# A change to a kernel

A Trainium2 kernel in raw Bass for eight cores. Each change is traced through the code before it is run; then its result is given, and at the end why.

## The inputs

From the reference program:

~~~python
kernel_name = 'mk_prb_d1_jaxref_2048_74f4a0'
def setup_inputs(seed: int = 0):
    np.random.seed(seed)
    _w = jnp.asarray
    def _L0_attn_setup():
        import jax, jax.numpy as jnp
        import numpy as np
        EPS = 1.1920929e-07
        def _rms(x):
            return x * jax.lax.rsqrt(jnp.mean(x * x, axis=-1, keepdims=True) + EPS)
        key = jax.random.key(seed)
        k0, k1, k2, k3 = jax.random.split(key, 4)
        B, S, D, DFF = (4, 2048, 2048, 8192)
        x = jax.random.normal(k0, (B, S, D), dtype=jnp.float32)
        w_qkv = jax.random.normal(k1, (3 * D, D), dtype=jnp.float32) * 0.02
        w_swiglu = jax.random.normal(k2, (2 * DFF, D), dtype=jnp.float32) * 0.02
        w_out = jax.random.normal(k3, (D, DFF), dtype=jnp.float32) * 0.02
        return {'x': x, 'w_qkv': w_qkv, 'w_swiglu': w_swiglu, 'w_out': w_out}
    _L0_attn_in = _L0_attn_setup()
    def _L0_ffn_setup():
        import jax, jax.numpy as jnp
        import numpy as np
        HIDDEN = 2048
        INTER = 8192
        SCALE = 64.0
        def fwht(x):
            orig_shape = x.shape
            n = orig_shape[-1]
            x = x.reshape(-1, n)
            h = 1
            while h < n:
                x = x.reshape(-1, n // (2 * h), 2, h)
                a, b = (x[:, :, 0, :], x[:, :, 1, :])
                x = jnp.stack([a + b, a - b], axis=2).reshape(-1, n)
                h *= 2
            return (x / jnp.sqrt(jnp.asarray(n, x.dtype))).reshape(orig_shape)
        key = jax.random.key(seed)
        ks = jax.random.split(key, 8)
        inp = jax.random.normal(ks[0], (4, 2048, HIDDEN), dtype=jnp.float32)
        SU_ug = jnp.where(jax.random.bernoulli(ks[1], 0.5, (HIDDEN,)), 1.0, -1.0).astype(jnp.float32)
        SU_dp = jnp.where(jax.random.bernoulli(ks[2], 0.5, (INTER,)), 1.0, -1.0).astype(jnp.float32)
        Wscale_ug = jax.random.uniform(ks[3], (2 * INTER,), jnp.float32, 0.5, 1.5)
        Wscale_dp = jax.random.uniform(ks[4], (HIDDEN,), jnp.float32, 0.5, 1.5)
        W_up = jax.random.normal(ks[5], (INTER, HIDDEN), dtype=jnp.float32) * 0.02
        W_gate = jax.random.normal(ks[6], (INTER, HIDDEN), dtype=jnp.float32) * 0.02
        W_down = jax.random.normal(ks[7], (HIDDEN, INTER), dtype=jnp.float32) * 0.02
        return {'input': inp, 'SU_ug': SU_ug, 'SU_dp': SU_dp, 'Wscale_ug': Wscale_ug, 'Wscale_dp': Wscale_dp, 'W_up': W_up, 'W_gate': W_gate, 'W_down': W_down}
    _L0_ffn_in = _L0_ffn_setup()
    _d = {
        "L0_attn_x": _L0_attn_in["x"],
        "L0_attn_w_qkv": _L0_attn_in["w_qkv"],
        "L0_attn_w_swiglu": _L0_attn_in["w_swiglu"],
        "L0_attn_w_out": _L0_attn_in["w_out"],
        "L0_ffn_SU_ug": _L0_ffn_in["SU_ug"],
        "L0_ffn_SU_dp": _L0_ffn_in["SU_dp"],
        "L0_ffn_Wscale_ug": _L0_ffn_in["Wscale_ug"],
        "L0_ffn_Wscale_dp": _L0_ffn_in["Wscale_dp"],
        "L0_ffn_W_up": _L0_ffn_in["W_up"],
        "L0_ffn_W_gate": _L0_ffn_in["W_gate"],
        "L0_ffn_W_down": _L0_ffn_in["W_down"],
    }
    _x0 = _d["L0_attn_x"]
    _d["L0_attn_x"] = jax.random.normal(jax.random.fold_in(jax.random.key(seed), 1), (2, 8192, 2048), dtype=_x0.dtype)
    del _x0
    return _d
~~~

## The kernel

This version passes the check below. Parts that the changes do not touch are left out, as marked.

~~~python
import numpy as np
import ml_dtypes
import concourse.bass as bass
import concourse.mybir as mybir
from contextlib import ExitStack
from concourse.bass_utils import run_bass_kernel_spmd
F32 = mybir.dt.float32
BF16 = mybir.dt.bfloat16
AF = mybir.ActivationFunctionType
ALU = mybir.AluOpType
D = 2048
T = 2048
NT = 4
TTK = 512
KCH = 16
NB = 48
NO = 16
EPS_RMS = 1.1920929e-07
EPS_LN = 1e-5
C1 = float(1.0 / (64.0 * np.sqrt(2048.0)))
C2 = float(1.0 / (64.0 * np.sqrt(8192.0)))
KB = 1024
def _had(n):
    h = np.array([[1.0]], np.float32)
    while h.shape[0] < n:
        h = np.block([[h, h], [h, -h]])
    return h
class Prog:
    def __init__(self, nc, es):
        self.nc = nc
        self.es = es
        ap = lambda *a, **k: nc.dram_tensor(*a, **k).ap()
        inp, mid = "ExternalInput", "Internal"
# ... lines 34 to 46 left out
        self.wscdp2 = ap("wscdp2", [128, 16], F32, kind=inp)
        self.su_dp2 = ap("su_dp2", [128, 64], F32, kind=inp)
        self.h128in = ap("h128in", [128, 128], BF16, kind=inp)
        self.out_fm = ap("out_fm", [D, T], F32, kind="ExternalOutput")
        self.mrow_sp = ap("mrow_sp", [NB, 128], F32, kind=mid)
        self.rows_sp = ap("rows_sp", [5, T], F32, kind=mid)
        self.xq_sp = ap("xq_sp", [NT, 128, KCH, TTK], BF16, kind=mid)
        self.r_sp = ap("r_sp", [NT, 128, KCH * TTK], BF16, kind=mid)
        self.y_sp = ap("y_sp", [NT, 128, KCH * TTK], BF16, kind=mid)
# ... lines 56 to 58 left out
        self.wdm_sp = ap("wdm_sp", [16, 128, 64 * 128], F32, kind=mid)
        self.wdh_sp = ap("wdh_sp", [16, 128, 64 * 128], BF16, kind=mid)
        sb = lambda *a: es.enter_context(nc.sbuf_tensor(*a))
# ... lines 62 to 73 left out
        self.bank = [es.enter_context(nc.psum_tensor(f"bank{i}", [128, TTK], F32)) for i in range(8)]
    def place(self, name, off, shape, dt):
        return self.nc.alloc_sbuf_tensor_at(name, shape, dt, offset=self.base + int(off))
    def at(self, name, kb, shape, dt):
        return self.place(name, (128 + kb) * KB, shape, dt)
    def sem(self, name):
        return self.es.enter_context(self.nc.semaphore(name))
    def sems(self, name, n):
        return [self.sem(f"{name}{i}") for i in range(n)]
    def w0(self, kc, c0, n):
        return self.big[:, kc * 2048 + c0:kc * 2048 + c0 + n]
    def w1(self, kc, c0, n):
        return self.big[:, 32768 + kc * 2048 + c0:32768 + kc * 2048 + c0 + n]
class Foreign:
    def __init__(self, g):
        self.g = g
        s = g.sem
        self.c_in = g.sems("f_c_in", 8)
        self.c_dv = s("f_c_dv")
        self.w_in = g.sems("f_w_in", 8)
        self.fm_in, self.tm_in = g.sems("f_fm_in", 5), g.sems("f_tm_in", 2)
        self.st_dv, self.sm_ac = s("f_st_dv"), s("f_sm_ac")
        self.mr_st, self.mb_in = s("f_mr_st"), s("f_mb_in")
        self.cen_dv = s("f_cen_dv")
        self.k_pe, self.sq_ac, self.sg_ac, self.e_ac = s("f_k_pe"), s("f_sq_ac"), s("f_sg_ac"), s("f_e_ac")
        self.v_pe, self.v_dv, self.a_dv, self.aw_dv = s("f_v_pe"), s("f_v_dv"), s("f_a_dv"), s("f_aw_dv")
        self.otm_in, self.ofm_in = s("o_tm_in"), s("o_fm_in")
        self.os_dv, self.os_ac, self.ov_dv = s("o_os_dv"), s("o_os_ac"), s("o_ov_dv")
        self.orow_st, self.obc_in = s("o_row_st"), s("o_bc_in")
        self.oxq_dv, self.oxq_st = s("o_xq_dv"), s("o_xq_st")
        self.rx_in, self.rx_dv, self.rx_st = g.sems("o_rx_in", 2), s("o_rx_dv"), g.sems("o_rx_st", 2)
        at = g.at
        self.xt = [at(f"f_xt{i}", 4 * i, [128, D], BF16) for i in range(2)]
        self.bco = at("f_bco", 8, [128, 512], F32)
        self.ot = [at(f"f_ot{i}", 10 + 2 * i, [128, TTK], F32) for i in range(2)]
        self.mbc = [at(f"f_mbc{i}", 14 + 0.5 * i, [128, 128], F32) for i in range(3)]
        self.acc_w = at("f_acc_w", 16, [128, D], F32)
        self.acc_kv = at("f_acc_kv", 24, [128, D], F32)
        self.xc = [at(f"f_xc{i}", 32 + 4 * i, [128, D], BF16) for i in range(5)]
# ... lines 113 to 118 left out
        self.os = at("f_os", 73.5, [128, 16], F32)
# ... lines 120 to 123 left out
        self.sudp = at("f_sudp", 74.75, [128, 64], F32)
        self.ps_k = g.bank[0:4]
        self.ps_v = g.bank[4:6]
    def sm(self, b, k, n=1):
        c = 16 * (b % 4) + k
        return self.smt[:, c:c + n]
    @staticmethod
    def own_first(b):
        return (b - 3) // 2 if b >= 3 and b % 2 == 1 and (b - 3) // 2 < NO else None
    @staticmethod
    def own_second(b):
        return (b - 4) // 2 if b >= 4 and b % 2 == 0 and (b - 4) // 2 < NO else None
# ... lines 136 to 176 left out
                q.dma_start(out=self.xo[:, :], in_=g.xo_fm[o]).then_inc(self.ofm_in, 16)
    def sync(self, s):
        g = self.g
        def mean_row(b):
            s.wait_ge(self.st_dv, 4 * b + 2)
            s.dma_start(out=g.mrow_sp[b:b + 1, :].rearrange("r t -> t r"),
                        in_=self.sm(b, 0)).then_inc(self.mr_st, 16)
            s.wait_ge(self.mr_st, 16 * (b + 1))
            if b >= 3:
                s.wait_ge(self.cen_dv, b - 2)
            s.dma_start(out=self.mbc[b % 3][:, :],
                        in_=g.mrow_sp[b].partition_broadcast(128)).then_inc(self.mb_in, 16)
        def rx_load(o, i):
            n = 4 * o + i
            if n >= 2:
                s.wait_ge(self.rx_st[n % 2], 16 * (n // 2))
            s.dma_start(out=self.rx[n % 2][:, :], in_=g.xo_fm[o][:, 512 * i:512 * i + 512]
                        ).then_inc(self.rx_in[n % 2], 16)
        mean_row(0)
        mean_row(1)
        s.dma_start(out=g.h128sb[:, :], in_=g.h128in[:, :]).then_inc(self.c_in[0], 16)
        s.dma_start(out=g.cmsk[:, :], in_=g.cmask[:, :]).then_inc(self.c_in[1], 16)
        s.dma_start(out=self.sudp[:, :], in_=g.su_dp2[:, :]).then_inc(self.c_in[2], 16)
        s.dma_start(out=g.suug[:, :], in_=g.su_ug2[:, :]).then_inc(self.c_in[3], 16)
        s.dma_start(out=self.tu[:, :], in_=g.wscu2[:, :]).then_inc(self.c_in[4], 16)
        s.dma_start(out=self.tg[:, :], in_=g.wscg2[:, :]).then_inc(self.c_in[5], 16)
        s.dma_start(out=self.td[:, :], in_=g.wscdp2[:, :]).then_inc(self.c_in[6], 16)
        for b in range(NB):
            if b + 2 < NB:
                mean_row(b + 2)
            o = self.own_first(b)
            if o is not None:
                rx_load(o, 0)
                rx_load(o, 1)
                s.wait_ge(self.ov_dv, 4 * (o + 1))
                s.dma_start(out=g.rows_sp[:, 128 * o:128 * o + 128].rearrange("r t -> t r"),
                            in_=self.os[:, 6:11], allow_slow_non_contiguous=True).then_inc(self.orow_st, 16)
                s.wait_ge(self.orow_st, 16 * (o + 1))
                s.dma_start(out=self.bco[:, :].rearrange("p (r t) -> p r t", r=4),
                            in_=g.rows_sp[0:4, 128 * o:128 * o + 128].partition_broadcast(128)
                            ).then_inc(self.obc_in, 16)
            o = self.own_second(b)
            if o is not None:
                s.wait_ge(self.oxq_dv, 8 * (o + 1))
                s.dma_start(out=g.xq_sp[o // 4][:, :, 128 * (o % 4):128 * (o % 4) + 128],
                            in_=self.xo[:, :].rearrange("p (k t) -> p k t", k=KCH)
                            ).then_inc(self.oxq_st, 16)
                for i in range(4):
                    n = 4 * o + i
                    s.wait_ge(self.rx_dv, 2 * (n + 1))
                    s.dma_start(out=g.res_sp[4 * i:4 * i + 4, :, 128 * o:128 * o + 128].rearrange(
                        "c p t -> p c t"),
                        in_=self.rx[n % 2][:, :].rearrange("p (c t) -> p c t", c=4)
                        ).then_inc(self.rx_st[n % 2], 16)
                    if i < 2:
                        rx_load(o, i + 2)
    def tensor(self, pe):
        g = self.g
        def keys(b):
            pe.wait_ge(self.cen_dv, b + 1)
            for c in range(4):
                if b == 0:
                    pe.wait_ge(self.w_in[c], 16)
                else:
                    pe.wait_ge(self.e_ac, 4 * (b - 1) + c + 1)
                for kc in range(KCH):
                    m = pe.matmul(self.ps_k[c][:, :], self.xc[b % 5][:, 128 * kc:128 * kc + 128],
                                  g.w0(kc, 512 * c, 512), start=(kc == 0), stop=(kc == KCH - 1))
                m.then_inc(self.k_pe, 1)
        def values(b):
            for c in range(4):
                n = 4 * b + c
                if b == 0:
                    pe.wait_ge(self.w_in[4 + c], 16)
                if n >= 2:
                    pe.wait_ge(self.v_dv, n - 1)
                for kc in range(KCH):
                    m = pe.matmul(self.ps_v[n % 2][:, :], self.xc[b % 5][:, 128 * kc:128 * kc + 128],
                                  g.w1(kc, 512 * c, 512), start=(kc == 0), stop=(kc == KCH - 1))
                m.then_inc(self.v_pe, 1)
        for b in range(NB):
            keys(b)
            if b >= 1:
                values(b - 1)
        values(NB - 1)
    def scalar(self, s):
        g = self.g
        def scale(b):
            s.wait_ge(self.st_dv, 4 * b + 3)
            s.activation(self.sm(b, 4), self.sm(b, 2), AF.Ln).then_inc(self.sm_ac, 1)
            s.wait_ge(self.sm_ac, 2 * b + 1)
            s.activation(self.sm(b, 5), self.sm(b, 4), AF.Exp, scale=-0.5).then_inc(self.sm_ac, 1)
        def own_scale(o):
            a = 5 * o
            s.wait_ge(self.os_dv, 4 * (o + 1))
            if o >= 1:
                s.wait_ge(self.orow_st, 16 * o)
            s.activation(self.os[:, 4:5], self.os[:, 2:3], AF.Ln).then_inc(self.os_ac, 1)
            s.activation(self.os[:, 5:6], self.os[:, 3:4], AF.Ln).then_inc(self.os_ac, 1)
            s.wait_ge(self.os_ac, a + 2)
            s.activation(self.os[:, 6:7], self.os[:, 4:5], AF.Exp, scale=-0.5).then_inc(self.os_ac, 1)
            s.activation(self.os[:, 11:12], self.os[:, 5:6], AF.Exp, scale=-0.5).then_inc(self.os_ac, 1)
            s.activation(self.os[:, 12:13], self.os[:, 4:5], AF.Exp, scale=0.5).then_inc(self.os_ac, 1)
        def square(b, c):
            s.wait_ge(self.k_pe, 4 * b + c + 1)
            if b or c:
                s.wait_ge(self.sq_ac, 4 * b + c)
            s.activation(self.junk[:, :], self.ps_k[c][:, :], AF.Square,
                         accum_out=self.sm(b, 6 + c)).then_inc(self.sq_ac, 1)
        scale(0)
        scale(1)
        for b in range(NB):
            square(b, 0)
            square(b, 1)
            if b + 2 < NB:
                scale(b + 2)
            square(b, 2)
            o = self.own_first(b)
            if o is not None:
                own_scale(o)
            square(b, 3)
            s.wait_ge(self.sq_ac, 4 * (b + 1))
            s.activation(self.junk[:, 0:4], self.sm(b, 6, 4), AF.Copy,
                         accum_out=self.sm(b, 10)).then_inc(self.sg_ac, 1)
            s.wait_ge(self.sg_ac, 3 * b + 1)
            s.activation(self.sm(b, 11), self.sm(b, 10), AF.Ln, scale=1.0 / D,
                         bias=self.sm(b, 3)).then_inc(self.sg_ac, 1)
            s.wait_ge(self.sg_ac, 3 * b + 2)
            s.activation(self.sm(b, 12), self.sm(b, 11), AF.Exp, scale=-0.5).then_inc(self.sg_ac, 1)
            s.wait_ge(self.sg_ac, 3 * b + 3)
            if b == 0:
                s.wait_ge(self.c_in[1], 16)
            if b >= 3:
                s.wait_ge(self.v_dv, 4 * (b - 2))
                s.wait_ge(self.aw_dv, b - 2)
            for c in range(4):
                s.activation(self.w[b % 3][:, 512 * c:512 * c + 512], self.ps_k[c][:, :], AF.Exp,
                             scale=self.sm(b, 12), bias=g.cmsk[:, b // 16:b // 16 + 1]
                             ).then_inc(self.e_ac, 1)
    def vector(self, v):
        g = self.g
        def stats(b):
            v.wait_ge(self.tm_in[b % 2], 16 * (b // 2 + 1))
            for c in range(4):
                m = v.bn_stats(self.bn[:, 6 * c:6 * c + 6], self.xt[b % 2][:, 512 * c:512 * c + 512])
            m.then_inc(self.st_dv, 1)
            v.wait_ge(self.st_dv, 4 * b + 1)
            if b >= 4:
                v.wait_ge(self.mr_st, 16 * (b - 3))
            v.bn_aggr(self.sm(b, 0, 2), self.bn[:, 0:24]).then_inc(self.st_dv, 1)
            v.wait_ge(self.st_dv, 4 * b + 2)
            v.tensor_scalar(self.sm(b, 2), self.sm(b, 1), 1.0 + EPS_RMS, EPS_RMS * EPS_LN,
                            ALU.mult, ALU.add).then_inc(self.st_dv, 1)
            v.wait_ge(self.st_dv, 4 * b + 3)
            v.tensor_single_scalar(self.sm(b, 3), self.sm(b, 2), EPS_RMS, ALU.mult
                                   ).then_inc(self.st_dv, 1)
        def centre(b):
            v.wait_ge(self.mb_in, 16 * (b + 1))
            v.wait_ge(self.fm_in[b % 5], 16 * (b // 5 + 1))
            x = self.xc[b % 5][:, :].rearrange("p (k t) -> p k t", k=KCH)
            v.tensor_sub(x, x, self.mbc[b % 3][:, :].unsqueeze(1).to_broadcast([128, KCH, 128])
                         ).then_inc(self.cen_dv, 1)
        def own_stats(o):
            v.wait_ge(self.otm_in, 16 * (o + 1))
            for c in range(4):
                m = v.bn_stats(self.bn[:, 24 + 6 * c:30 + 6 * c], self.xo[:, 512 * c:512 * c + 512])
            m.then_inc(self.os_dv, 1)
            v.wait_ge(self.os_dv, 4 * o + 1)
            v.bn_aggr(self.os[:, 0:2], self.bn[:, 24:48]).then_inc(self.os_dv, 1)
            v.wait_ge(self.os_dv, 4 * o + 2)
            v.tensor_scalar(self.os[:, 2:3], self.os[:, 1:2], 1.0 + EPS_RMS, EPS_RMS * EPS_LN,
                            ALU.mult, ALU.add).then_inc(self.os_dv, 1)
            v.tensor_single_scalar(self.os[:, 3:4], self.os[:, 1:2], EPS_LN, ALU.add
                                   ).then_inc(self.os_dv, 1)
        def own_rows(o):
            v.wait_ge(self.os_ac, 5 * (o + 1))
            v.tensor_mul(self.os[:, 7:8], self.os[:, 0:1], self.os[:, 6:7]).then_inc(self.ov_dv, 1)
            v.tensor_single_scalar(self.os[:, 8:9], self.os[:, 11:12], 1.0, ALU.add
                                   ).then_inc(self.ov_dv, 1)
            v.tensor_mul(self.os[:, 9:10], self.os[:, 0:1], self.os[:, 11:12]).then_inc(self.ov_dv, 1)
            v.scalar_tensor_tensor(self.os[:, 10:11], self.os[:, 11:12], C1, self.os[:, 12:13],
                                   ALU.mult, ALU.mult).then_inc(self.ov_dv, 1)
        def bcast(r):
            return self.bco[:, 128 * r:128 * r + 128].unsqueeze(1).to_broadcast([128, 4, 128])
        def own_xq(o):
            v.wait_ge(self.ofm_in, 16 * (o + 1))
            v.wait_ge(self.obc_in, 16 * (o + 1))
            for i in range(4):
                n = 4 * o + i
                x = self.xo[:, 512 * i:512 * i + 512].rearrange("p (k t) -> p k t", k=4)
                t = self.ot[i % 2][:, :].rearrange("p (k t) -> p k t", k=4)
                v.tensor_mul(t, x, bcast(0)).then_inc(self.oxq_dv, 1)
                v.wait_ge(self.oxq_dv, 2 * n + 1)
                v.tensor_sub(x, t, bcast(1)).then_inc(self.oxq_dv, 1)
        def own_res(o, i):
            n = 4 * o + i
            v.wait_ge(self.rx_in[n % 2], 16 * (n // 2 + 1))
            x = self.rx[n % 2][:, :].rearrange("p (k t) -> p k t", k=4)
            v.tensor_mul(x, x, bcast(2)).then_inc(self.rx_dv, 1)
            v.wait_ge(self.rx_dv, 2 * n + 1)
            v.tensor_sub(x, x, bcast(3)).then_inc(self.rx_dv, 1)
        def consts():
            v.memset(g.onesm[:, :], 1.0)
# ... lines 380 to 410 left out
            else:
                v.tensor_add(self.acc_w[:, :], self.acc_w[:, :], self.w[b % 3][:, :]
                             ).then_inc(self.aw_dv, 1)
        stats(0)
        stats(1)
        centre(0)
        for b in range(NB + 1):
# ... lines 418 to 437 left out
def gk(t, j):
    return 32 * t + j
def gv(t, j):
    return 32 * t + 16 + j
def gq(t, j):
    return 128 + 16 * t + j
def early(j):
    return (j + 1) * 5 // 8
# ... lines 446 to 458 left out
        at = g.at
        self.slot = [at(f"w_slot{i}", 16 * i, [128, KCH * TTK], BF16) for i in range(2)]
        self.kb = at("w_kb", 32, [128, KCH * TTK], BF16)
# ... lines 462 to 474 left out
        self.ps_s = g.bank[6]
        self.ps_c = g.bank[7]
    @staticmethod
    def sl(t, i):
        return t[:, i * TTK:(i + 1) * TTK]
    def xq(self, t):
        return self.slot[0] if t == 0 else self.xa[(t - 1) % 2]
    def yt(self, t):
        return self.slot[1 - t]
# ... lines 484 to 489 left out
    def sync(self, s):
        g, f = self.g, self.f
        def tile(t, dst, sem):
            s.dma_start(out=dst[:, :], in_=g.xq_sp[t].rearrange("p k t -> p (k t)")).then_inc(sem, 16)
        def r_store(t, j):
            n = 16 * t + j
            s.wait_ge(self.r_dv, n + 1)
            s.dma_start(out=self.sl(g.r_sp[t], j), in_=self.rb[j % 2][:, :]).then_inc(self.r_st[j % 2], 16)
        s.wait_ge(f.oxq_st, 16 * NO)
        s.wait_ge(f.rx_st[0], 16 * 2 * NO)
        s.wait_ge(f.rx_st[1], 16 * 2 * NO)
        s.wait_ge(f.st_dv, 4 * NB)
        s.wait_ge(f.cen_dv, NB)
        tile(0, self.slot[0], self.xq_in[0])
        s.wait_ge(self.cr_pe, 32)
        tile(1, self.slot[1], self.xq_in[1])
        for t in range(NT):
            for j in range(10):
                r_store(t, j)
            s.wait_ge(self.c_pe, gv(t, 15) + 1)
            if t < 2:
                tile(t + 2, self.slot[t], self.xq_in[t])
            elif t == 2:
                tile(0, self.slot[0], self.xq_in[0])
            else:
                tile(1, self.xa[0], self.xq_in[2])
                tile(2, self.xa[1], self.xq_in[3])
            for j in range(10, KCH):
                r_store(t, j)
        s.wait_ge(self.r_st[0], 16 * 32)
        s.wait_ge(self.r_st[1], 16 * 32)
        for t in range(NT):
            if t >= 1:
                s.wait_ge(self.y_dv, 16 * t)
            s.dma_start(out=self.rt[:, :], in_=g.r_sp[t]).then_inc(self.r_in, 16)
            if t == 1:
                s.wait_ge(self.c_pe, gq(1, 15) + 1)
                tile(3, self.xa[0], self.xq_in[2])
            if t == 2:
                for j in range(KCH):
                    self.y_store(s, 2, j)
# ... lines 531 to 610 left out
    def scalar(self, s):
        f = self.f
        def leave(n, group, dst):
            s.wait_ge(self.c_pe, group + 1)
            s.copy(dst, self.ps_a[n % 3][:, :]).then_inc(self.cp_ac, 1)
            if n >= 2:
                s.wait_ge(self.s_pe, n - 1)
            s.activation(self.sqb[n % 2][:, :], self.ps_a[n % 3][:, :], AF.Square).then_inc(self.sq_ac, 1)
        def ratio(t, j):
            n = 16 * t + j
            s.wait_ge(self.sc_dv, 2 * (n + 1))
            s.copy(self.g.carry[:, j:j + 1], self.wc[n % 2][:, TTK - 1:TTK]).then_inc(self.rc_ac, 1)
            s.copy(self.g.carry[:, 16 + j:17 + j], self.kvc[n % 2][:, TTK - 1:TTK]).then_inc(self.rc_ac, 1)
            s.wait_ge(self.rc_ac, 4 * n + 1)
            s.activation(self.wc[n % 2][:, :], self.wc[n % 2][:, :], AF.Ln,
                         bias=self.g.eps[:, 1:2]).then_inc(self.rc_ac, 1)
            s.wait_ge(self.rc_ac, 4 * n + 3)
            s.activation(self.wc[n % 2][:, :], self.wc[n % 2][:, :], AF.Exp, scale=-1.0
                         ).then_inc(self.rc_ac, 1)
        def weight(t, j):
            n = 16 * t + j
            s.wait_ge(self.ks_dv, n + 1)
            s.activation(self.sl(self.kb, j), self.tmp[n % 2][:, :], AF.Exp).then_inc(self.x_ac, 1)
        for t in range(NT):
            for j in range(KCH):
                n = 16 * t + j
                if t >= 1:
                    s.wait_ge(self.sc_dv, 2 * (16 * (t - 1) + j + 1))
                else:
                    s.wait_ge(f.v_pe, 4 * NB)
                leave(n, gk(t, j), self.sl(self.kb, j))
                if t >= 1 and j < 6:
                    ratio(t - 1, 10 + j)
            self.sigma(s, t)
            weight(t, 0)
            for j in range(KCH):
                if j + 1 < KCH:
                    weight(t, j + 1)
                for i in range(early(j - 1) if j else 0, early(j)):
                    ratio(t, i)
        for t in range(NT):
            for j in range(KCH):
                n = 64 + 16 * t + j
                if t == 0:
                    if j == 0:
                        s.wait_ge(self.c_pe, gv(3, 15) + 1)
                else:
                    if j == 0:
                        self.sigma(s, 4 + t - 1)
                    s.wait_ge(self.z_dv, 16 * (t - 1) + j + 1)
                leave(n, gq(t, j), self.sl(self.kq, j))
                if t == 0 and j < 6:
                    ratio(3, 10 + j)
                if t >= 1 and j < 8:
                    self.act_sigmoid(s, 16 * (t - 1) + 2 * j)
                    self.act_sigmoid(s, 16 * (t - 1) + 2 * j + 1)
# ... lines 667 to 689 left out
    def vector(self, v):
        g = self.g
        def scaled(t, j):
            n = 16 * t + j
            if j == 0:
                v.wait_ge(self.sg_ac, 2 * (t + 1))
                v.wait_ge(self.cp_ac, 16 * (t + 1))
            if n >= 2:
                v.wait_ge(self.x_ac, n - 1)
            v.tensor_mul(self.tmp[n % 2][:, :], self.sl(self.kb, j), self.sig[:, :]).then_inc(self.ks_dv, 1)
        def value(t, j):
            n = 16 * t + j
            v.wait_ge(self.x_ac, n + 1)
            v.wait_ge(self.c_pe, gv(t, j) + 1)
            if n >= 8:
                v.wait_ge(self.sc_dv, 2 * (n - 7))
            v.tensor_mul(self.sl(self.wvr, n % 8), self.ps_v[n % 3][:, :], self.sl(self.kb, j)
                         ).then_inc(self.wv_dv, 1)
        def running(t, j):
            n = 16 * t + j
            if t >= 1:
                v.wait_ge(self.rc_ac, 4 * (n - 16) + 2)
            if n >= 2:
                v.wait_ge(self.r_dv, n - 1)
            w, wv = self.sl(self.kb, j), self.sl(self.wvr, n % 8)
            v.tensor_tensor_scan(self.wc[n % 2][:, :], w, w, g.carry[:, j:j + 1], ALU.add, ALU.bypass
                                 ).then_inc(self.sc_dv, 1)
            v.wait_ge(self.wv_dv, n + 1)
            v.tensor_tensor_scan(self.kvc[n % 2][:, :], wv, wv, g.carry[:, 16 + j:17 + j], ALU.add,
                                 ALU.bypass).then_inc(self.sc_dv, 1)
        def ratio(t, j):
            n = 16 * t + j
            v.wait_ge(self.rc_ac, 4 * (n + 1))
            if n >= 2:
                v.wait_ge(self.r_st[j % 2], 16 * (n // 2))
            v.tensor_mul(self.rb[j % 2][:, :], self.kvc[n % 2][:, :], self.wc[n % 2][:, :]
                         ).then_inc(self.r_dv, 1)
        v.wait_ge(self.cr_pe, 32)
        v.tensor_copy(g.carry[:, :], self.ps_c[:, 0:32]).then_inc(self.cr_dv, 1)
        v.wait_ge(self.cr_dv, 1)
        for t in range(NT):
            scaled(t, 0)
            for j in range(KCH):
                if j + 1 < KCH:
                    scaled(t, j + 1)
                value(t, j)
                for i in range(early(j - 1) if j else 0, early(j)):
                    running(t, i)
                    if i >= 1:
                        ratio(t, i - 1)
            for i in range(10, KCH):
                running(t, i)
                ratio(t, i - 1)
            ratio(t, KCH - 1)
        for t in range(1, NT):
            for j in range(8):
                self.query(v, t - 1, 2 * j)
                self.query(v, t - 1, 2 * j + 1)
                self.result(v, t - 1, 2 * j)
                self.result(v, t - 1, 2 * j + 1)
NSLOT = 768
NPIECE = 128
RING = 5
NXH = 32
XO = 18
WO = XO + 3 * NXH + 3
def unit_done(n):
    m = n - WO
    if not 0 <= m < 3 * NPIECE or m % 3 == 0:
        return None
    return 2 * (m // 3) + m % 3 - 1
# ... lines 761 to 763 left out
def slot_of(n):
    r, m = divmod(n, 192)
    if m < 128:
        return 2 * r, r % 2, m
    return 2 * r + 1, r % 2, m - 128
class Ffn:
    def __init__(self, g, own):
# ... lines 771 to 775 left out
        self.sg_ac, self.mid_dv = s("ff_sg_ac"), s("ff_mid_dv")
        self.b_in, self.ob_dv, self.ob_st = g.sems("ff_b_in", 2), s("ff_ob_dv"), g.sems("ff_ob_st", 2)
        self.xh_in, self.xh_dv, self.xh_pe, self.xh_st = s("xh_in"), s("xh_dv"), s("xh_pe"), s("xh_st")
        self.wm_st, self.wd_in, self.wd_dv = s("ff_wm_st"), g.sems("ff_wd_in", 3), s("ff_wd_dv")
        self.wd_pe, self.wd_ac, self.wd_st = s("ff_wd_pe"), s("ff_wd_ac"), s("ff_wd_st")
        at = g.at
        self.ring = [at(f"ff_ring{i}", kb, [128, 2048], BF16) for i, kb in enumerate((52, 56, 60, 64, 48))]
        self.sg = [at(f"ff_sg{i}", 32 + 2 * i, [128, TTK], F32) for i in range(2)]
        self.ob = [at(f"ff_ob{i}", 36 + 2 * i, [128, TTK], F32) for i in range(2)]
        self.wx = [at(f"ff_wx{i}", kb, [128, 1024], F32) for i, kb in enumerate((40, 44, 68))]
        self.wb = [at(f"ff_wb{i}", 72 + 2 * i, [128, 1024], BF16) for i in range(2)]
        self.we = at("ff_we", 76, [128, 1024], BF16)
        self.s0 = at("ff_s0", 76, [128, 128], F32)
# ... lines 789 to 791 left out
        self.ps_h = [g.bank[3], g.bank[6]]
    def mid(self, k, t):
        return self.g.big[:, k * 1024 + t * TTK:k * 1024 + (t + 1) * TTK]
    def actt(self, k, t):
        return self.own.slot[1 - t][:, k * TTK:(k + 1) * TTK]
# ... lines 797 to 800 left out
    def nout(st, oc, t):
        return 32 * (st // 2) + 2 * oc + t
# ... lines 803 to 820 left out
    def sync(self, s):
# ... lines 822 to 825 left out
        def base_load(m):
            st, oc, t = 2 * (m // 32) + 1, (m % 32) // 2, m % 2
            tt = 2 * (m // 32 % 2) + t
            if m >= 2:
                s.wait_ge(self.ob_st[t], 16 * (m // 2))
            src = g.res_sp if st < 4 else g.proj_sp
            s.dma_start(out=self.ob[t][:, :], in_=src[oc][:, tt * TTK:(tt + 1) * TTK]).then_inc(self.b_in[t], 16)
        def store(m):
            st, oc, t = 2 * (m // 32) + 1, (m % 32) // 2, m % 2
# ... lines 835 to 839 left out
        def unit_load(u):
            src = g.wdT[u] if u < NPIECE else g.wdm_sp[(u - NPIECE) // 8][
                :, 1024 * (u % 8):1024 * (u % 8) + 1024]
            s.dma_start(out=self.wx[2 * u % 3][:, :], in_=src).then_inc(self.wd_in[2 * u % 3], 16)
        def xh_load(x):
            tt, pc = divmod(x, 8)
            if x >= 1:
                s.wait_ge(self.xh_pe, 2 * x)
            s.dma_start(out=self.wb[0][:, :].rearrange("p (k t) -> p k t", k=KCH),
                        in_=g.xq_sp[tt][:, :, 64 * pc:64 * pc + 64]).then_inc(self.xh_in, 16)
            if x >= 2:
                s.wait_ge(self.xh_dv, 11 * (x - 2) + 3)
            s.dma_start(out=self.s0[:, 64 * (x % 2):64 * (x % 2) + 64],
                        in_=g.rows_sp[4, 64 * x:64 * x + 64].partition_broadcast(128)
                        ).then_inc(self.xh_in, 16)
        for n in range(NSLOT):
            st, h, i = slot_of(n)
# ... lines 857 to 889 left out
                    for t in range(2):
                        base_load(self.nout(st, oc + 1, t))
            u = unit_done(n)
            if u is not None and u < NPIECE:
                s.wait_ge(self.wd_dv, 6 * (u + 1))
                s.dma_start(out=g.wdm_sp[u // 8].rearrange("p (a k o) -> p a k o", a=8, k=8)[
                    :, :, u % 8, :],
                    in_=self.wx[(2 * u + 1) % 3][:, :].rearrange("p (a o) -> p a o", a=8)
                    ).then_inc(self.wm_st, 16)
                s.wait_ge(self.wm_st, 16 * (u + 1))
                unit_load(u + 2)
            elif u is not None:
                s.wait_ge(self.wd_dv, 6 * u + 4)
                if u + 2 < 2 * NPIECE:
                    unit_load(u + 2)
            u = unit_done(n - 2) if n >= 2 else None
            if u is not None and u >= NPIECE:
                k = u - NPIECE
                s.wait_ge(self.wd_ac, 2 * (k + 1))
# ... lines 909 to 964 left out
    def scalar(self, s):
        g, own = self.g, self.own
        for n in range(NSLOT):
            st, h, i = slot_of(n)
            if n == 0:
                own.sigma(s, 7)
            if st % 2 == 0 and i % 2 == 1:
                p = i // 2
                for t in range(2):
                    m = self.nmid(st, p, t)
                    s.wait_ge(self.f_pe, 2 * n + t + 1)
                    if m >= 2:
                        s.wait_ge(self.mid_dv, m - 1)
                    if st < 4:
                        s.activation(self.sg[t][:, :], self.ps_g[t][:, :], AF.Silu).then_inc(self.sg_ac, 1)
                    else:
                        s.activation(self.sg[t][:, :], self.ps_g[t][:, :], AF.Silu,
                                     scale=g.combg[:, p:p + 1]).then_inc(self.sg_ac, 1)
            if 1 <= n < 17:
                own.act_sigmoid(s, 48 + n - 1)
            u = unit_done(n - 1) if n >= 1 else None
            if u is not None and u >= NPIECE:
                k = u - NPIECE
                if k >= 1:
                    s.wait_ge(self.wd_st, 16 * k)
                for c in range(2):
                    s.wait_ge(self.wd_pe, 2 * k + c + 1)
                    s.activation(self.we[:, c * TTK:(c + 1) * TTK], self.ps_h[c][:, :], AF.Copy,
                                 scale=C2).then_inc(self.wd_ac, 1)
    def vector(self, v):
        g, own = self.g, self.own
        def transform(o):
            u, r = divmod(o, 6)
            s, d = divmod(r, 2)
            first, other = self.wx[2 * u % 3], self.wx[(2 * u + 1) % 3]
            src = other if s == 1 else first
            dst = first if s == 1 else other
            if s == 2 and u >= NPIECE:
                dst = self.wb[u % 2]
                if u >= NPIECE + 2:
                    v.wait_ge(self.wd_pe, 2 * (u - NPIECE - 1))
            width = 128 * 2 ** s
            i3 = src[:, :].rearrange("p (b two w) -> p b two w", two=2, w=width)
            o3 = dst[:, :].rearrange("p (b two w) -> p b two w", two=2, w=width)
            if o == 0:
                v.wait_ge(self.xh_dv, 11 * NXH)
            if r == 0:
                v.wait_ge(self.wd_in[2 * u % 3], 16 * (u // 3 + 1))
            if o >= 1:
                v.wait_ge(self.wd_dv, o - d)
            if d == 0:
                v.tensor_add(o3[:, :, 0, :], i3[:, :, 0, :], i3[:, :, 1, :]).then_inc(self.wd_dv, 1)
            else:
                v.tensor_sub(o3[:, :, 1, :], i3[:, :, 0, :], i3[:, :, 1, :]).then_inc(self.wd_dv, 1)
        def xh_scale(x):
            v.wait_ge(self.xh_in, 32 * (x + 1))
# ... lines 1021 to 1096 left out
        def sync(s):
            f.sync(s)
            own.sync(s)
            ffn.sync(s)
# ... lines 1101 to 1104 left out
        def vector(v):
            f.vector(v)
            own.vector(v)
            ffn.vector(v)
        def scalar(s):
            f.scalar(s)
            own.scalar(s)
            ffn.scalar(s)
# ... lines 1113 to 1123 left out
def _tile_w(wT):
    K, O = wT.shape
# ... lines 1126 to 1128 left out
def _prep_inputs(L0_attn_x, L0_attn_w_qkv, L0_attn_w_swiglu, L0_attn_w_out,
# ... lines 1130 to 1150 left out
    shared = dict(
        wqkvT=wqkvT, wswT=wswT, wugT=wugT, woutT=woutT, wdT=wdT,
        su_ug2=c2v(L0_ffn_SU_ug, 16), su_dp2=c2v(L0_ffn_SU_dp, 64),
        wscu2=c2v(np.asarray(L0_ffn_Wscale_ug, np.float32)[:8192], 64),
        wscg2=c2v(np.asarray(L0_ffn_Wscale_ug, np.float32)[8192:], 64),
        wscdp2=c2v(L0_ffn_Wscale_dp, 16),
        h128in=_had(128).astype(ml_dtypes.bfloat16))
    in_maps = []
    for c in range(8):
        b, l = divmod(c, 4)
# ... lines 1161 to 1167 left out
        m.update(xf_fm=xf_fm, xf_tm=xf_tm, xo_fm=f(xfm[b, NO * l:NO * l + NO]),
                 xo_tm=f(xtm[b, NO * l:NO * l + NO]), cmask=cm)
# ... lines 1170 to 1181 left out
~~~

## The check

Each version is built for the chip and then run in the instruction-level simulator with its race detector on. The run must end, and the outputs must be finite and agree with the reference within bounds. A version can fail by a data race, a semaphore race, a deadlock, NaN or inf, wrong values, a read of memory that it has not written, or a refusal by the build. The simulator fills memory that was never written with NaN and refuses most reads of bytes that still belong to an earlier tile.

## Change 1, to the kernel above

~~~diff
--- before.py
+++ after.py
@@ -47,9 +47,9 @@
         self.wscdp2 = ap("wscdp2", [128, 16], F32, kind=inp)
         self.su_dp2 = ap("su_dp2", [128, 64], F32, kind=inp)
         self.h128in = ap("h128in", [128, 128], BF16, kind=inp)
+        self.eye = ap("eye", [128, 128], F32, kind=inp)
         self.out_fm = ap("out_fm", [D, T], F32, kind="ExternalOutput")
-        self.mrow_sp = ap("mrow_sp", [NB, 128], F32, kind=mid)
-        self.rows_sp = ap("rows_sp", [5, T], F32, kind=mid)
+        self.s0_sp = ap("s0_sp", [NO, 128, 128], F32, kind=mid)
         self.xq_sp = ap("xq_sp", [NT, 128, KCH, TTK], BF16, kind=mid)
         self.r_sp = ap("r_sp", [NT, 128, KCH * TTK], BF16, kind=mid)
         self.y_sp = ap("y_sp", [NT, 128, KCH * TTK], BF16, kind=mid)
@@ -89,24 +89,29 @@
         self.g = g
         s = g.sem
         self.c_in = g.sems("f_c_in", 8)
+        self.on_dv = s("f_on_dv")
         self.c_dv = s("f_c_dv")
         self.w_in = g.sems("f_w_in", 8)
         self.fm_in, self.tm_in = g.sems("f_fm_in", 5), g.sems("f_tm_in", 2)
         self.st_dv, self.sm_ac = s("f_st_dv"), s("f_sm_ac")
-        self.mr_st, self.mb_in = s("f_mr_st"), s("f_mb_in")
+        self.dg_dv, self.mb_pe = s("f_dg_dv"), s("f_mb_pe")
         self.cen_dv = s("f_cen_dv")
         self.k_pe, self.sq_ac, self.sg_ac, self.e_ac = s("f_k_pe"), s("f_sq_ac"), s("f_sg_ac"), s("f_e_ac")
         self.v_pe, self.v_dv, self.a_dv, self.aw_dv = s("f_v_pe"), s("f_v_dv"), s("f_a_dv"), s("f_aw_dv")
         self.otm_in, self.ofm_in = s("o_tm_in"), s("o_fm_in")
         self.os_dv, self.os_ac, self.ov_dv = s("o_os_dv"), s("o_os_ac"), s("o_ov_dv")
-        self.orow_st, self.obc_in = s("o_row_st"), s("o_bc_in")
+        self.odg_dv, self.ob_pe, self.ob_ac, self.os_st = s("o_dg_dv"), s("o_b_pe"), s("o_b_ac"), s("o_s_st")
         self.oxq_dv, self.oxq_st = s("o_xq_dv"), s("o_xq_st")
         self.rx_in, self.rx_dv, self.rx_st = g.sems("o_rx_in", 2), s("o_rx_dv"), g.sems("o_rx_st", 2)
         at = g.at
         self.xt = [at(f"f_xt{i}", 4 * i, [128, D], BF16) for i in range(2)]
         self.bco = at("f_bco", 8, [128, 512], F32)
         self.ot = [at(f"f_ot{i}", 10 + 2 * i, [128, TTK], F32) for i in range(2)]
-        self.mbc = [at(f"f_mbc{i}", 14 + 0.5 * i, [128, 128], F32) for i in range(3)]
+        self.odg = at("f_odg", 10, [128, 640], F32)
+        self.eye = at("f_eye", 14, [128, 128], F32)
+        self.dg = at("f_dg", 14.5, [128, 128], F32)
+        self.ones = at("f_ones", 15, [128, 128], F32)
+        self.s0 = at("f_s0", 15.5, [128, 128], F32)
         self.acc_w = at("f_acc_w", 16, [128, D], F32)
         self.acc_kv = at("f_acc_kv", 24, [128, D], F32)
         self.xc = [at(f"f_xc{i}", 32 + 4 * i, [128, D], BF16) for i in range(5)]
@@ -124,6 +129,9 @@
         self.sudp = at("f_sudp", 74.75, [128, 64], F32)
         self.ps_k = g.bank[0:4]
         self.ps_v = g.bank[4:6]
+        self.ps_m = [g.bank[6][:, 128 * i:128 * i + 128] for i in range(2)]
+        self.ps_s = g.bank[6][:, 256:384]
+        self.ps_b = g.bank[7]
     def sm(self, b, k, n=1):
         c = 16 * (b % 4) + k
         return self.smt[:, c:c + n]
@@ -177,23 +185,13 @@
                 q.dma_start(out=self.xo[:, :], in_=g.xo_fm[o]).then_inc(self.ofm_in, 16)
     def sync(self, s):
         g = self.g
-        def mean_row(b):
-            s.wait_ge(self.st_dv, 4 * b + 2)
-            s.dma_start(out=g.mrow_sp[b:b + 1, :].rearrange("r t -> t r"),
-                        in_=self.sm(b, 0)).then_inc(self.mr_st, 16)
-            s.wait_ge(self.mr_st, 16 * (b + 1))
-            if b >= 3:
-                s.wait_ge(self.cen_dv, b - 2)
-            s.dma_start(out=self.mbc[b % 3][:, :],
-                        in_=g.mrow_sp[b].partition_broadcast(128)).then_inc(self.mb_in, 16)
         def rx_load(o, i):
             n = 4 * o + i
             if n >= 2:
                 s.wait_ge(self.rx_st[n % 2], 16 * (n // 2))
             s.dma_start(out=self.rx[n % 2][:, :], in_=g.xo_fm[o][:, 512 * i:512 * i + 512]
                         ).then_inc(self.rx_in[n % 2], 16)
-        mean_row(0)
-        mean_row(1)
+        s.dma_start(out=self.eye[:, :], in_=g.eye[:, :]).then_inc(self.c_in[7], 16)
         s.dma_start(out=g.h128sb[:, :], in_=g.h128in[:, :]).then_inc(self.c_in[0], 16)
         s.dma_start(out=g.cmsk[:, :], in_=g.cmask[:, :]).then_inc(self.c_in[1], 16)
         s.dma_start(out=self.sudp[:, :], in_=g.su_dp2[:, :]).then_inc(self.c_in[2], 16)
@@ -202,19 +200,12 @@
         s.dma_start(out=self.tg[:, :], in_=g.wscg2[:, :]).then_inc(self.c_in[5], 16)
         s.dma_start(out=self.td[:, :], in_=g.wscdp2[:, :]).then_inc(self.c_in[6], 16)
         for b in range(NB):
-            if b + 2 < NB:
-                mean_row(b + 2)
             o = self.own_first(b)
             if o is not None:
                 rx_load(o, 0)
                 rx_load(o, 1)
-                s.wait_ge(self.ov_dv, 4 * (o + 1))
-                s.dma_start(out=g.rows_sp[:, 128 * o:128 * o + 128].rearrange("r t -> t r"),
-                            in_=self.os[:, 6:11], allow_slow_non_contiguous=True).then_inc(self.orow_st, 16)
-                s.wait_ge(self.orow_st, 16 * (o + 1))
-                s.dma_start(out=self.bco[:, :].rearrange("p (r t) -> p r t", r=4),
-                            in_=g.rows_sp[0:4, 128 * o:128 * o + 128].partition_broadcast(128)
-                            ).then_inc(self.obc_in, 16)
+                s.wait_ge(self.ob_ac, 2 * (o + 1))
+                s.dma_start(out=g.s0_sp[o], in_=self.s0[:, :]).then_inc(self.os_st, 16)
             o = self.own_second(b)
             if o is not None:
                 s.wait_ge(self.oxq_dv, 8 * (o + 1))
@@ -243,9 +234,25 @@
                     m = pe.matmul(self.ps_k[c][:, :], self.xc[b % 5][:, 128 * kc:128 * kc + 128],
                                   g.w0(kc, 512 * c, 512), start=(kc == 0), stop=(kc == KCH - 1))
                 m.then_inc(self.k_pe, 1)
-        def values(b):
+        def spread(b):
+            pe.wait_ge(self.dg_dv, b + 1)
+            if b >= 2:
+                pe.wait_ge(self.cen_dv, b - 1)
+            pe.matmul(self.ps_m[b % 2], self.ones[:, :], self.dg[:, :], start=True, stop=True
+                      ).then_inc(self.mb_pe, 1)
+        def own_spread(o):
+            pe.wait_ge(self.odg_dv, 5 * (o + 1))
+            if o >= 1:
+                pe.wait_ge(self.ob_ac, 2 * o)
+            pe.matmul(self.ps_b[:, :], self.ones[:, :], self.odg[:, 0:512], start=True, stop=True
+                      ).then_inc(self.ob_pe, 1)
+            pe.matmul(self.ps_s, self.ones[:, :], self.odg[:, 512:640], start=True, stop=True
+                      ).then_inc(self.ob_pe, 1)
+        def values(b, o):
             for c in range(4):
                 n = 4 * b + c
+                if o is not None and c == 2:
+                    own_spread(o)
                 if b == 0:
                     pe.wait_ge(self.w_in[4 + c], 16)
                 if n >= 2:
@@ -254,11 +261,16 @@
                     m = pe.matmul(self.ps_v[n % 2][:, :], self.xc[b % 5][:, 128 * kc:128 * kc + 128],
                                   g.w1(kc, 512 * c, 512), start=(kc == 0), stop=(kc == KCH - 1))
                 m.then_inc(self.v_pe, 1)
+        pe.wait_ge(self.on_dv, 1)
+        spread(0)
+        spread(1)
         for b in range(NB):
             keys(b)
+            if b + 2 < NB:
+                spread(b + 2)
             if b >= 1:
-                values(b - 1)
-        values(NB - 1)
+                values(b - 1, self.own_first(b))
+        values(NB - 1, None)
     def scalar(self, s):
         g = self.g
         def scale(b):
@@ -269,8 +281,6 @@
         def own_scale(o):
             a = 5 * o
             s.wait_ge(self.os_dv, 4 * (o + 1))
-            if o >= 1:
-                s.wait_ge(self.orow_st, 16 * o)
             s.activation(self.os[:, 4:5], self.os[:, 2:3], AF.Ln).then_inc(self.os_ac, 1)
             s.activation(self.os[:, 5:6], self.os[:, 3:4], AF.Ln).then_inc(self.os_ac, 1)
             s.wait_ge(self.os_ac, a + 2)
@@ -313,6 +323,15 @@
                 s.activation(self.w[b % 3][:, 512 * c:512 * c + 512], self.ps_k[c][:, :], AF.Exp,
                              scale=self.sm(b, 12), bias=g.cmsk[:, b // 16:b // 16 + 1]
                              ).then_inc(self.e_ac, 1)
+            if o is not None:
+                s.wait_ge(self.ob_pe, 2 * o + 1)
+                if o >= 1:
+                    s.wait_ge(self.rx_dv, 8 * o)
+                s.copy(self.bco[:, :], self.ps_b[:, :]).then_inc(self.ob_ac, 1)
+                s.wait_ge(self.ob_pe, 2 * o + 2)
+                if o >= 1:
+                    s.wait_ge(self.os_st, 16 * o)
+                s.copy(self.s0[:, :], self.ps_s).then_inc(self.ob_ac, 1)
     def vector(self, v):
         g = self.g
         def stats(b):
@@ -321,8 +340,6 @@
                 m = v.bn_stats(self.bn[:, 6 * c:6 * c + 6], self.xt[b % 2][:, 512 * c:512 * c + 512])
             m.then_inc(self.st_dv, 1)
             v.wait_ge(self.st_dv, 4 * b + 1)
-            if b >= 4:
-                v.wait_ge(self.mr_st, 16 * (b - 3))
             v.bn_aggr(self.sm(b, 0, 2), self.bn[:, 0:24]).then_inc(self.st_dv, 1)
             v.wait_ge(self.st_dv, 4 * b + 2)
             v.tensor_scalar(self.sm(b, 2), self.sm(b, 1), 1.0 + EPS_RMS, EPS_RMS * EPS_LN,
@@ -330,11 +347,14 @@
             v.wait_ge(self.st_dv, 4 * b + 3)
             v.tensor_single_scalar(self.sm(b, 3), self.sm(b, 2), EPS_RMS, ALU.mult
                                    ).then_inc(self.st_dv, 1)
+            if b >= 1:
+                v.wait_ge(self.mb_pe, b)
+            v.tensor_scalar_mul(self.dg[:, :], self.eye[:, :], self.sm(b, 0)).then_inc(self.dg_dv, 1)
         def centre(b):
-            v.wait_ge(self.mb_in, 16 * (b + 1))
+            v.wait_ge(self.mb_pe, b + 1)
             v.wait_ge(self.fm_in[b % 5], 16 * (b // 5 + 1))
             x = self.xc[b % 5][:, :].rearrange("p (k t) -> p k t", k=KCH)
-            v.tensor_sub(x, x, self.mbc[b % 3][:, :].unsqueeze(1).to_broadcast([128, KCH, 128])
+            v.tensor_sub(x, x, self.ps_m[b % 2].unsqueeze(1).to_broadcast([128, KCH, 128])
                          ).then_inc(self.cen_dv, 1)
         def own_stats(o):
             v.wait_ge(self.otm_in, 16 * (o + 1))
@@ -356,11 +376,15 @@
             v.tensor_mul(self.os[:, 9:10], self.os[:, 0:1], self.os[:, 11:12]).then_inc(self.ov_dv, 1)
             v.scalar_tensor_tensor(self.os[:, 10:11], self.os[:, 11:12], C1, self.os[:, 12:13],
                                    ALU.mult, ALU.mult).then_inc(self.ov_dv, 1)
+            v.wait_ge(self.ov_dv, 4 * (o + 1))
+            for r in range(5):
+                v.tensor_scalar_mul(self.odg[:, 128 * r:128 * r + 128], self.eye[:, :],
+                                    self.os[:, 6 + r:7 + r]).then_inc(self.odg_dv, 1)
         def bcast(r):
             return self.bco[:, 128 * r:128 * r + 128].unsqueeze(1).to_broadcast([128, 4, 128])
         def own_xq(o):
             v.wait_ge(self.ofm_in, 16 * (o + 1))
-            v.wait_ge(self.obc_in, 16 * (o + 1))
+            v.wait_ge(self.ob_ac, 2 * (o + 1))
             for i in range(4):
                 n = 4 * o + i
                 x = self.xo[:, 512 * i:512 * i + 512].rearrange("p (k t) -> p k t", k=4)
@@ -411,6 +435,8 @@
             else:
                 v.tensor_add(self.acc_w[:, :], self.acc_w[:, :], self.w[b % 3][:, :]
                              ).then_inc(self.aw_dv, 1)
+        v.memset(self.ones[:, :], 1.0).then_inc(self.on_dv, 1)
+        v.wait_ge(self.c_in[7], 16)
         stats(0)
         stats(1)
         centre(0)
@@ -776,13 +802,13 @@
         self.sg_ac, self.mid_dv = s("ff_sg_ac"), s("ff_mid_dv")
         self.b_in, self.ob_dv, self.ob_st = g.sems("ff_b_in", 2), s("ff_ob_dv"), g.sems("ff_ob_st", 2)
         self.xh_in, self.xh_dv, self.xh_pe, self.xh_st = s("xh_in"), s("xh_dv"), s("xh_pe"), s("xh_st")
-        self.wm_st, self.wd_in, self.wd_dv = s("ff_wm_st"), g.sems("ff_wd_in", 3), s("ff_wd_dv")
+        self.wm_st, self.wd_in, self.wd_dv = g.sems("ff_wm_st", 2), g.sems("ff_wd_in", 2), s("ff_wd_dv")
         self.wd_pe, self.wd_ac, self.wd_st = s("ff_wd_pe"), s("ff_wd_ac"), s("ff_wd_st")
         at = g.at
         self.ring = [at(f"ff_ring{i}", kb, [128, 2048], BF16) for i, kb in enumerate((52, 56, 60, 64, 48))]
         self.sg = [at(f"ff_sg{i}", 32 + 2 * i, [128, TTK], F32) for i in range(2)]
         self.ob = [at(f"ff_ob{i}", 36 + 2 * i, [128, TTK], F32) for i in range(2)]
-        self.wx = [at(f"ff_wx{i}", kb, [128, 1024], F32) for i, kb in enumerate((40, 44, 68))]
+        self.wx = [at(f"ff_wx{i}", kb, [128, 1024], F32) for i, kb in enumerate((40, 44, 68, 72))]
         self.wb = [at(f"ff_wb{i}", 72 + 2 * i, [128, 1024], BF16) for i in range(2)]
         self.we = at("ff_we", 76, [128, 1024], BF16)
         self.s0 = at("ff_s0", 76, [128, 128], F32)
@@ -840,7 +866,7 @@
         def unit_load(u):
             src = g.wdT[u] if u < NPIECE else g.wdm_sp[(u - NPIECE) // 8][
                 :, 1024 * (u % 8):1024 * (u % 8) + 1024]
-            s.dma_start(out=self.wx[2 * u % 3][:, :], in_=src).then_inc(self.wd_in[2 * u % 3], 16)
+            s.dma_start(out=self.wx[2 * (u % 2)][:, :], in_=src).then_inc(self.wd_in[u % 2], 16)
         def xh_load(x):
             tt, pc = divmod(x, 8)
             if x >= 1:
@@ -850,7 +876,7 @@
             if x >= 2:
                 s.wait_ge(self.xh_dv, 11 * (x - 2) + 3)
             s.dma_start(out=self.s0[:, 64 * (x % 2):64 * (x % 2) + 64],
-                        in_=g.rows_sp[4, 64 * x:64 * x + 64].partition_broadcast(128)
+                        in_=g.s0_sp[x // 2][:, 64 * (x % 2):64 * (x % 2) + 64]
                         ).then_inc(self.xh_in, 16)
         for n in range(NSLOT):
             st, h, i = slot_of(n)
@@ -890,18 +916,18 @@
                     for t in range(2):
                         base_load(self.nout(st, oc + 1, t))
             u = unit_done(n)
-            if u is not None and u < NPIECE:
+            if u is not None:
                 s.wait_ge(self.wd_dv, 6 * (u + 1))
-                s.dma_start(out=g.wdm_sp[u // 8].rearrange("p (a k o) -> p a k o", a=8, k=8)[
-                    :, :, u % 8, :],
-                    in_=self.wx[(2 * u + 1) % 3][:, :].rearrange("p (a o) -> p a o", a=8)
-                    ).then_inc(self.wm_st, 16)
-                s.wait_ge(self.wm_st, 16 * (u + 1))
-                unit_load(u + 2)
-            elif u is not None:
-                s.wait_ge(self.wd_dv, 6 * u + 4)
+                if u >= NPIECE - 2 and u <= NPIECE:
+                    for i in range(2):
+                        s.wait_ge(self.wm_st[i], 16 * (63 if u < NPIECE else 64))
                 if u + 2 < 2 * NPIECE:
                     unit_load(u + 2)
+                if u < NPIECE:
+                    s.dma_start(out=g.wdm_sp[u // 8].rearrange("p (a k o) -> p a k o", a=8, k=8)[
+                        :, :, u % 8, :],
+                        in_=self.wx[2 * (u % 2) + 1][:, :].rearrange("p (a o) -> p a o", a=8)
+                        ).then_inc(self.wm_st[u % 2], 16)
             u = unit_done(n - 2) if n >= 2 else None
             if u is not None and u >= NPIECE:
                 k = u - NPIECE
@@ -996,20 +1022,25 @@
         def transform(o):
             u, r = divmod(o, 6)
             s, d = divmod(r, 2)
-            first, other = self.wx[2 * u % 3], self.wx[(2 * u + 1) % 3]
+            first = self.wx[2 * (u % 2)]
+            other = self.wx[2 * (u % 2) + 1] if u < NPIECE else self.wx[1]
             src = other if s == 1 else first
             dst = first if s == 1 else other
             if s == 2 and u >= NPIECE:
                 dst = self.wb[u % 2]
-                if u >= NPIECE + 2:
+                if u < NPIECE + 2:
+                    v.wait_ge(self.wm_st[1], 16 * 64)
+                else:
                     v.wait_ge(self.wd_pe, 2 * (u - NPIECE - 1))
+            if r == 0 and 2 <= u <= NPIECE + 1:
+                v.wait_ge(self.wm_st[u % 2 if u < NPIECE else 0], 16 * (min(u, NPIECE) // 2))
             width = 128 * 2 ** s
             i3 = src[:, :].rearrange("p (b two w) -> p b two w", two=2, w=width)
             o3 = dst[:, :].rearrange("p (b two w) -> p b two w", two=2, w=width)
             if o == 0:
                 v.wait_ge(self.xh_dv, 11 * NXH)
             if r == 0:
-                v.wait_ge(self.wd_in[2 * u % 3], 16 * (u // 3 + 1))
+                v.wait_ge(self.wd_in[u % 2], 16 * (u // 2 + 1))
             if o >= 1:
                 v.wait_ge(self.wd_dv, o - d)
             if d == 0:
@@ -1154,7 +1185,7 @@
         wscu2=c2v(np.asarray(L0_ffn_Wscale_ug, np.float32)[:8192], 64),
         wscg2=c2v(np.asarray(L0_ffn_Wscale_ug, np.float32)[8192:], 64),
         wscdp2=c2v(L0_ffn_Wscale_dp, 16),
-        h128in=_had(128).astype(ml_dtypes.bfloat16))
+        h128in=_had(128).astype(ml_dtypes.bfloat16), eye=np.eye(128, dtype=np.float32))
     in_maps = []
     for c in range(8):
         b, l = divmod(c, 4)
~~~

### Trace

1. Hunks, in order.
- DRAM: `eye` in; `mrow_sp` and `rows_sp` out; `s0_sp` [16,128,128] F32 in.
- Semaphores: `on_dv`, `dg_dv`, `mb_pe`, `odg_dv`, `ob_pe`, `ob_ac`, `os_st` new; `mr_st`, `mb_in`, `orow_st`, `obc_in` gone.
- SBUF: `odg` at 10 to 12.5 KiB (over `ot`), `eye` 14, `dg` 14.5, `ones` 15, `s0` 15.5 to 16; `mbc` gone.
- PSUM: `ps_m` = bank 6 columns 0:256 in two halves, `ps_s` = bank 6 columns 256:384, `ps_b` = bank 7.
- Foreign.sync: mean rows and row broadcasts go; `eye` load on `c_in[7]` and `s0` store on `os_st` come.
- Foreign.tensor: `spread`, `own_spread`.
- Foreign.scalar: `orow_st` wait goes, copies of `ps_b` and `ps_s` come.
- Foreign.vector: `dg`, `odg` writes, `centre` reads `ps_m`, memset of `ones`.
- Ffn: four `wx`, two `wm_st`, two `wd_in`; `xh_load` reads `s0_sp`; load/store order and transform waits change.
- Inputs: `eye` supplied as fp32.

2. New values. `ones.T @ diag(mean)` gives out[p, t] = mean[t], which is what `mbc` held. `own_spread` yields rows 0..3 in `ps_b` (512 fp32, one bank) and row 4 in `ps_s`. Operands are SBUF fp32 and PSUM outputs; `centre` has one PSUM tensor input and one SBUF input, legal. `eye` is loaded under `c_in[7]` and vector waits `c_in[7]` 16 before `stats(0)`; `ones` is ordered by `on_dv`. Whether a left-out line also uses `c_in[7]` is not printed.

3. `ps_m` bytes: does `spread(b)` overwrite a half still being read? It waits `cen_dv` >= b-1, so `centre(b-2)` has finished: b=2 waits 1, b=47 waits 46. Same half is safe. `dg` is single; `stats(b)` waits `mb_pe` >= b before rewriting it, so that closes as well. Deadlock here? `spread(b+2)` follows `keys(b)`, needs `dg_dv` b+3, and `dg(b+2)` needs `mb_pe` b+2, given by `spread(b+1)` already issued. No cycle among these.

4. The halves share bank 6. First trip: PE finishes `spread(0)`, `mb_pe`=1. Vector's `stats(1)` ends with the `dg` write, `dg_dv`=2. PE then runs `spread(1)`, which for b=1 waits only `dg_dv` 2, writing columns 128:256. Vector next runs `centre(0)`, which waits `mb_pe` >= 1 (already met) and `fm_in[0]`, reading columns 0:128 of the same bank over all 128 partitions. Nothing orders that read with `spread(1)`'s write in either direction: `spread(1)` has no `cen_dv` wait, and `centre(0)` does not wait for `mb_pe` 2. The Trainium skill's PSUM page says a TensorE write and a VectorE read of one bank and quadrant at once collide even on disjoint columns, and that guarding must be by bank, not address. This is an unordered bank conflict.

5. `ps_s` in the same bank: after the exps of b, ScalarE copies `ps_s`, counted only in `ob_ac`. PE's `keys(b+1)` waits `e_ac`, which precedes those copies, then `spread(b+3)` writes bank 6 with no `ob_ac` wait. Again unordered at bank level, though `keys` puts long work in between.

6. `odg` over `ot`: `own_xq(o)` writes `ot` only after `ob_ac` 2(o+1), which follows both PE reads of `odg`. The opposite reuse, `own_rows(o)` after `own_xq(o-1)`, is on one engine, and `own_rows` waits `ov_dv` 4(o+1), counted on its own VectorE instructions after `own_xq(o-1)`, before it writes `odg`; the exact spot in the vector loop is left out. `own_spread` sits between value chunks 1 and 2; whether vector drains those chunks before `own_rows` is in left-out lines, so a cycle there cannot be decided. `bco` rewrite waits `rx_dv` 8*o, which is all four `own_res(o-1)`; `ps_b` rewrite waits `ob_ac` 2*o. Those close.

7. `s0` and `os_st`. The store `s.dma_start(out=g.s0_sp[o], in_=self.s0[:, :]).then_inc(self.os_st, 16)` runs for o=0..15, final value 256. Who waits? `os_st` is a new name, so every use is in the diff: the only wait is ScalarE's `s.wait_ge(self.os_st, 16 * o)`, at most 16*15 = 240 for o=15. The store for o=15 is never waited for. The old code waited `orow_st` 16*(o+1) inline on sync, and that wait went with the block.

8. Consequence one: Own.sync waits `oxq_st`, both `rx_st`, `st_dv` and `cen_dv`, then `tile(0, self.slot[0], ...)`. `w_slot0` spans 0 to 16 KiB and `f_s0` lies at 15.5 to 16 KiB. The load overwrites the source of store 15 without any wait on it. Could queue order cover that? `s0_sp[15]` store precedes on the same sync queue, but the DMA page says completion is not FIFO per issuing engine and the ordering an author has is the completion semaphore. `oxq_st` and `rx_st` belong to other DMAs. The pair is unordered in SBUF.

9. Consequence two: `xh_load(30)` and `xh_load(31)` read `g.s0_sp[15]` in DRAM, again with no wait for 256. In time the store has long landed, yet no semaphore edge says so. For o <= 14, ScalarE has seen the count, so an ordering path can exist.

10. Ffn rotation. Units alternate `wx[0]/wx[1]` and `wx[2]/wx[3]`; load u+2 follows `wd_dv` 6(u+1), so `first` is free. u=2 waits `wm_st[0]` 16, u=3 `wm_st[1]` 16, u=127 `wm_st[1]` 16*63, matching one store per parity. Units 128 and 129 use `wx[1]` and wait `wm_st[0]` 16*64, the store of unit 126. `wb` lies over `wx[3]`; units 128 and 129 wait `wm_st[1]` 16*64, the store of unit 127. Sync at u=126 waits 63 on each before loading unit 128; stores 0..125 give exactly 63 each, so no hang. At u=128 it waits 64. `wd_in[u % 2]` at 16*(u//2+1) fits. A store u is issued only after vector waited for store u-2, so two never share a count. `wx[3]` over the head of `wb[0]`: transform 0 waits `xh_dv` 11*32; the internals of the xh steps are left out.

11. Weighing. The arithmetic and the Ffn rotation hold. Two faults stand on printed lines: the bank 6 sharing between `spread(1)` and `centre(0)`, met first, and the unawaited sixteenth `s0` store, whose source `slot[0]` overwrites and whose destination `xh_load` reads. Both lack an ordering edge whatever the schedule. The forecast is that the race detector reports a data race.

Verdict before the run: it fails with a data race (chance of passing: 4 in 100).

### Result

The version failed with a data race.

~~~text
PsumBankConflict: PSUM bank conflict (core 0): PE WRITE(bank6) and the earlier DVE READ(bank6) both use PSUM bank 6, partitions 0-31, and nothing orders them: the earlier instruction is DVE instruction #18 and engine PE is only synchronized with DVE instructions through #17.
Prior Instruction I-39926 : DVE TensorTensor out=[dt.bfloat16@f_xc0_56_set:[[2048, 128], [1, 2048]]] in=[dt.bfloat16@f_xc0_56_set:[[2048, 128], [1, 2048]], dt.float32@bank6_set:[[512, 128], [0, 16], [1, 128]]] op=AluOpType.subtract  update:S[f_cen_dv]++1
Current Instruction I-2284 :  PE Matmult out=[dt.float32@bank6_set+128:[[512, 128], [1, 128]]] in=[dt.float32@f_dg_51_set:[[128, 128], [1, 128]], dt.float32@f_ones_52_set:[[128, 128], [1, 128]]] start_tensor_calc=True stop_tensor_calc=True tile_size=(128, 128) tile_position=(0, 0)  update:S[f_mb_pe]++1
~~~

## Trying a fix

Step 4 found it: DVE #18 is `centre(0)`, reading `bank6_set`; I-2284 is `spread(1)`, writing `bank6_set+128`, with PE synchronized through #17. The repair must order each centre between neighbouring spreads, and also close the `ps_s` sharing of step 5 and the missing `os_st` wait of steps 7 to 9.

~~~diff
--- before.py
+++ after.py
@@ -249,9 +249,7 @@
             pe.matmul(self.ps_s, self.ones[:, :], self.odg[:, 512:640], start=True, stop=True
                       ).then_inc(self.ob_pe, 1)
-        def values(b, o):
+        def values(b):
             for c in range(4):
                 n = 4 * b + c
-                if o is not None and c == 2:
-                    own_spread(o)
                 if b == 0:
                     pe.wait_ge(self.w_in[4 + c], 16)
@@ -267,9 +265,13 @@
         for b in range(NB):
             keys(b)
+            o = self.own_first(b - 1)
+            if o is not None:
+                own_spread(o)
+                pe.wait_ge(self.ob_ac, 2 * (o + 1))
             if b + 2 < NB:
                 spread(b + 2)
             if b >= 1:
-                values(b - 1, self.own_first(b))
-        values(NB - 1, None)
+                values(b - 1)
+        values(NB - 1)
     def scalar(self, s):
         g = self.g
@@ -352,5 +354,5 @@
             v.tensor_scalar_mul(self.dg[:, :], self.eye[:, :], self.sm(b, 0)).then_inc(self.dg_dv, 1)
         def centre(b):
-            v.wait_ge(self.mb_pe, b + 1)
+            v.wait_ge(self.mb_pe, min(b + 2, NB))
             v.wait_ge(self.fm_in[b % 5], 16 * (b // 5 + 1))
             x = self.xc[b % 5][:, :].rearrange("p (k t) -> p k t", k=KCH)
@@ -525,4 +527,5 @@
         s.wait_ge(f.rx_st[0], 16 * 2 * NO)
         s.wait_ge(f.rx_st[1], 16 * 2 * NO)
+        s.wait_ge(f.os_st, 16 * NO)
         s.wait_ge(f.st_dv, 4 * NB)
         s.wait_ge(f.cen_dv, NB)
~~~

`centre(b)` now follows `spread(b+1)` and precedes `spread(b+2)`. The own spreads follow `keys`, whose `cen_dv` wait covers earlier centres, and the `ob_ac` wait finishes both copies before the next spread. The count 256 covers the last `s0` store. The risks are the left-out vector order, where a centre ahead of its next `stats` would deadlock, and the overlap of `wx[3]` with `wb` after the xh steps. A pass is somewhat more likely than not. Chance of passing: 56 in 100.

The patched version passed the check.

The run confirms the bank 6 order within the simulator; it did not go to a chip. The guess at left-out vector order held. The `mb_pe` count in `centre` removes the reported pair: `centre(0)` now follows `spread(1)`. The overlap that `centre` and the next `spread` lose is the fault itself, since both use bank 6. PE's `ob_ac` wait is for the read of `ps_s` in bank 6; the copy of `ps_b` in bank 7 comes before it in ScalarE's order. "missing `os_st` wait" is likely false: `oxq_st` 256 already covered store 15. No run tested that wait or the `own_spread` move alone.

## Why change 1 failed

A bank and quadrant are guarded as one, disjoint columns included; the rule comes from the message and the Trainium skill's PSUM page. Splitting one bank into column halves on the same quadrants is no double buffer. Before the change `centre` read `mbc`, three SBUF buffers, so this hazard could not arise. A run on the chip would go wrong if the accesses overlap: that page reports `PSUM_COLLISION`, status 1004 and wrong read data.

The trace in hindsight. The forecast was right. Step 4 decided it, with the exact pair.

Step 8, "The pair is unordered in SBUF", is false by the DMA page, likely: the later `xq_sp` store has 128 partitions, so k = 16, and each strongly ordered increment follows that engine's earlier writes. Sync waits `oxq_st` 256 before `tile(0, ...)`. The same covers step 9 and, for the second of its two faults only, step 11's "Both lack an ordering edge whatever the schedule"; the bank 6 pair does lack one. The patched version adds the `os_st` wait, so its run does not test this.

Step 10, "over the head of `wb[0]`": `wx[3]` spans 72 to 76 KiB, all of both `wb`.

Step 5's "unordered" is not settled by the printed lines: `own_xq` waits `ob_ac` and may order the pair, but its place in the vector loop is left out, and no run shows it as a fault. Step 5 also passed over a second sharing: `own_spread` writes `ps_s` in bank 6, which a `centre` reads on VectorE. Whether change 1 ordered those two rests on the same left-out loop; the patch orders them. Step 6 also leans on that loop. The patched version keeps `ps_s` in bank 6 and orders it by `ob_ac`.

To carry over. When a change puts two buffers into one PSUM bank, check every access of one against every access of the other by another engine in the same quadrant, reads and writes alike, first trips included; a wait that protects only the same columns does not protect the bank.
